# A change to a kernel

A Trainium2 kernel in raw Bass. Each change is traced through the code before it is run; then its result is given, and at the end why.

## The inputs

From the reference program:

~~~python
kernel_name = 'mk_recurrent_d2_jaxref_r8_7cdef3'
~~~

The reference program's inputs, by name, type and shape:

~~~text
L0_attn_batch: float32 [4, 1024, 128]
L0_attn_Wq: float32 [128, 128]
L0_attn_bq: float32 [128]
L0_attn_Wk: float32 [128, 128]
L0_attn_bk: float32 [128]
L0_attn_Wv: float32 [128, 128]
L0_attn_bv: float32 [128]
L0_attn_Wo: float32 [128, 128]
L0_attn_bo: float32 [128]
L0_ffn_ln1_w: float32 [128]
L0_ffn_ln1_b: float32 [128]
L0_ffn_ln2_w: float32 [128]
L0_ffn_ln2_b: float32 [128]
L0_ffn_conv_w: float32 [128, 1, 3]
L0_ffn_attn_w: float32 [128, 384]
L0_ffn_proj_w: float32 [128, 128]
L0_ffn_router_w: float32 [128, 4]
L0_ffn_expert_wv: float32 [4, 128, 1024]
L0_ffn_expert_proj: float32 [4, 512, 128]
L1_attn_w_qkv: float32 [384, 128]
L1_attn_w_proj: float32 [128, 128]
L1_ffn_Wqkv: float32 [6, 128, 3072]
L1_ffn_q_scale: float32 [6, 64]
L1_ffn_k_scale: float32 [6, 64]
L1_ffn_Wo: float32 [6, 1024, 128]
L1_ffn_ln_g: float32 [6, 128]
L1_ffn_ln_b: float32 [6, 128]
L1_ffn_W1: float32 [6, 128, 682]
L1_ffn_b1: float32 [6, 682]
L1_ffn_W2: float32 [6, 341, 128]
L1_ffn_b2: float32 [6, 128]
~~~

## The kernel

This version passes the check below. Parts that the changes do not touch are left out, as marked.

~~~python
from contextlib import ExitStack
from itertools import count
import numpy as np
import concourse.bass as bass
from concourse import mybir
ALU = mybir.AluOpType
ACT = mybir.ActivationFunctionType
# ... lines 8 to 13 stand in the diff
L = 1024
T = B * L
CH = 512
NCH = T // CH
NT = T // P
TILES = L // P
QUAD = 32
EPS = 1e-5
MASKED = -1e30
HEADS = 16
HD = C // HEADS
HG = 4
GROUPS = HEADS // HG
PRODUCTS = ((0, 0), (0, 1), (0, 2), (1, 0), (1, 1), (2, 0))
STACK = len(PRODUCTS) * HD
ROW_HALF = 64
SHIFT_ROW = 32
RING_CA = 3
STACK_LOADS = 16 * (4 * len(PRODUCTS) + 2)
E = 4
DFF = 512
LAYERS = 6
DH = 64
# ... lines 37 to 39 left out
WIN = 32
DI = int(C * 4 * 2 / 3)
DCH = [(o, min(P, DI - o)) for o in range(0, DI, P)]
QK_SCALE = 8.0
LEAST_SQUARE = 1e-24
LENGTH_SCALE = 1024.0
LOG_AND_EXP = "natural_log_exp_and_others"
FIRST_SEM = 150
class Stage:
    def __init__(self, nc, name):
        self.nc, self.name, self.ctx, self.sems = nc, name, ExitStack(), []
    def __enter__(self):
        return self
    def __exit__(self, kind, *rest):
        if kind is None and self.sems:
            self.nc.all_engine_barrier(sems_to_clear=range(FIRST_SEM, FIRST_SEM + len(self.sems)))
        self.ctx.close()
        return False
    def sem(self, name):
        number = FIRST_SEM + len(self.sems)
        self.sems.append(self.ctx.enter_context(self.nc.semaphore(f"{self.name}_{name}", num=number)))
        return self.sems[-1]
    def sb(self, name, shape, dt=F32):
        return self.ctx.enter_context(self.nc.sbuf_tensor(f"{name}_of_{self.name}", shape, dt))
class Chain:
    def __init__(self, eng, sem, n=0):
        self.eng, self.sem, self.n = eng, sem, n
    def __call__(self, ins):
        self.n += 1
        ins.then_inc(self.sem, 1)
        self.eng.wait_ge(self.sem, self.n)
def chunk(c):
    return slice(c * CH, (c + 1) * CH)
def load_constants(nc, pairs):
    with Stage(nc, "load") as st:
        loaded = st.sem("loaded")
        with nc.Block() as block:
            @block.sync
            def _(sp):
                for dst, src in pairs:
                    sp.dma_start(dst, src).then_inc(loaded, 16)
                sp.wait_ge(loaded, 16 * len(pairs))
NORM_GROUPS = (tuple(range(NCH // 2)), tuple(range(NCH // 2, NCH)))
def layernorm(nc, name, ps, k, src, dst, weight=None, bias=None, fetches=(), late_weight=False):
    with Stage(nc, name) as st:
        centred, square = st.sb("centred", [P, NT, P]), st.sb("square", [P, 2, CH])
        total, root = st.sb("total", [P, NT]), st.sb("root", [P, NT])
        turned, kept, squared, spread = (st.sem(n) for n in ("turned", "kept", "squared", "spread"))
        evened, rooted, inverted, scaled = (st.sem(n) for n in ("evened", "rooted", "inverted", "scaled"))
        late_scaled, backs, done = st.sem("late_scaled"), st.sem("backs"), st.sem("done")
# ... lines 90 to 99 left out
        with nc.Block() as block:
            @block.sync
            def _(sp):
                for to, of in fetches:
                    sp.dma_start(to, of).then_inc(fetched, 16)
                if fetches:
                    sp.wait_ge(fetched, 16 * len(fetches))
            @block.gpsimd
            def _(pool):
                for c in by_pool:
                    pool.wait_ge(inverted, 1 + (c in NORM_GROUPS[1]))
                    scale(nc.gpsimd, c).then_inc(scaled, 1)
            @block.tensor
            def _(pe):
                def turn(c):
                    if c >= 4:
                        pe.wait_ge(kept, c - 3)
                    for t in range(4):
                        a = c * CH + t * P
                        last = nc.tensor.matmul(ps[:, c % 4, t * P:(t + 1) * P], src[:, a:a + P], k["centre"][:, :],
                                                start=True, stop=True)
                    last.then_inc(turned, 1)
                def back(c):
# ... lines 123 to 129 left out
                        last = nc.tensor.transpose(ps[:, 4 + c % 4, t * P:(t + 1) * P], centred[:, 4 * c + t, :], k["ident"][:, :])
# ... lines 131 to 199 left out
    b, at = divmod(s, TILES)
    if at in TASKS_AT:
# ... lines 202 to 211 left out
        total, ratio = st.sb("total", [P, TILES]), st.sb("ratio", [P, 2, TILES])
        norm = st.sb("norm", [P, 1])
        task_ready, task_out = st.sem("task_ready"), st.sem("task_out")
        scored, topped, shifted, raised = (st.sem(n) for n in ("scored", "topped", "shifted", "raised"))
        ratios, weighed, turned, turned_out = (st.sem(n) for n in ("ratios", "weighed", "turned", "turned_out"))
        gathered, evened, chain = st.sem("gathered"), st.sem("evened"), st.sem("chain")
# ... lines 218 to 256 left out
                def turn(s):
                    pe.wait_ge(weighed, s + 1)
                    if s:
                        pe.wait_ge(turned_out, s)
                    for j in range(TILES):
                        last = nc.tensor.transpose(ps[:, 4 + j // 4, j % 4 * P:(j % 4 + 1) * P], prob[:, s % 3, j, :],
                                                   k["ident"][:, :])
                    last.then_inc(turned, 1)
                def gather(s):
                    pe.wait_ge(turned_out, s + 1)
                    if s % 4 == 0 and s:
                        pe.wait_ge(evened, s // 4)
                    for j in range(TILES):
                        last = nc.tensor.matmul(ps[:, 6, s % 4 * P:(s % 4 + 1) * P], v[:, s // TILES % 2, j, :],
                                                probT[:, s % 2, j, :], start=j == 0, stop=j == TILES - 1)
                    last.then_inc(gathered, 1)
# ... lines 273 to 305 left out
                def copy_out(s):
                    act.wait_ge(turned, s + 1)
                    if s >= 2:
                        act.wait_ge(gathered, s - 1)
                    nc.scalar.activation(probT[:, s % 2].rearrange("p j q -> p (j q)"),
                                         ps[:, 4:6, :].rearrange("p a n -> p (a n)"), ACT.Copy).then_inc(turned_out, 1)
# ... lines 312 to 370 left out
            def _(pool):
                clear_stacks(pool, nc, cleared, stacks, zeros)
                for s in range(NT):
                    pool.wait_ge(ratios, s + 1)
                    nc.gpsimd.tensor_tensor(prob[:, s % 3], prob[:, s % 3], ratio[:, s % 2].unsqueeze(2)
                                            .to_broadcast([P, TILES, P]), ALU.mult).then_inc(weighed, 1)
def causal_convolution(nc, taps, h, out):
    with Stage(nc, "conv") as st:
        chain = st.sem("chain")
# ... lines 380 to 383 left out
            def _(dve):
                link = Chain(dve, chain)
                link(nc.vector.tensor_scalar(ov, hv, taps[:, 2:3], None, ALU.mult))
                for back in (1, 2):
                    link(nc.vector.scalar_tensor_tensor(out=ov[:, :, back:], in0=hv[:, :, :L - back],
                                                        scalar=taps[:, 2 - back:3 - back], in1=ov[:, :, back:],
                                                        op0=ALU.mult, op1=ALU.add))
def causal_stacks(nc, ctx, name):
    sb = lambda n, shape: ctx.enter_context(nc.sbuf_tensor(f"{n}_of_{name}", shape, BF16))
    return [(sb(f"queries{s}", [P, HG // 2, L]), sb(f"keys{s}", [P, HG // 2, L])) for s in range(RING_CA)], sb("zeros", [2, L])
def clear_stacks(pool, nc, cleared, stacks, zeros):
    link = Chain(pool, cleared)
# ... lines 396 to 399 left out
        for half in (SHIFT_ROW, ROW_HALF + SHIFT_ROW):
# ... lines 401 to 403 left out
    for to, dram, side in zip(stacks[slot], (q_parts, k_parts), range(2)):
# ... lines 405 to 421 left out
        turned, valued = st.sem("turned"), st.sem("valued")
        high, rested, middle, low = (st.sem(n) for n in ("high", "rested", "middle", "low"))
        stored, v_out, fetched = [st.sem(f"stored{n}") for n in range(4)], st.sem("v_out"), st.sem("fetched")
# ... lines 425 to 502 left out
                def add(i):
                    pool.wait_ge(turned, i + 1)
                    pool.wait_ge(bank_used, i + 1)
                    nc.gpsimd.tensor_tensor(value[:, i % 2, :], value[:, i % 2, :], sine[:, i % 2, :], ALU.add).then_inc(valued, 1)
# ... lines 507 to 542 left out
    both = []
# ... lines 544 to 561 left out
def causal_attention(nc, name, ps, k, q_parts, k_parts, totals, inverses, vtok, stacks, zeros, proj, out, residual):
    scale = float(1.0 / np.sqrt(HD))
    with Stage(nc, name) as st:
        prob = st.sb("prob", [P, 2, HG, CH])
        values = st.sb("values", [P, 2, TILES, HG, QUAD])
        summed = st.sb("summed", [P, 2, 2, CH])
# ... lines 568 to 571 left out
        rows = st.sb("rows", [2 * HG, L], BF16)
        cleared, copied = st.sem("cleared"), st.sem("copied")
        loaded, placed = ([st.sem(f"{n}{s}") for s in range(RING_CA)] for n in ("loaded", "placed"))
# ... lines 575 to 577 left out
        scored, raised, weighed, acc_out = (st.sem(n) for n in ("scored", "raised", "weighed", "acc_out"))
# ... lines 579 to 582 left out
        def place_of(n, pieces, width):
            if pieces == 4:
                return pair[:, n % 2, n // 2 * width:(n // 2 + 1) * width]
            return pair[:, n, 0:width] if pieces == 2 else lone[:, 0:width]
        with nc.Block() as block:
# ... lines 588 to 806 left out
            def _(dve):
                pairs, lones = count(), count()
                negate, reduced = Chain(dve, negated), [0, 0]
                def maximum(m):
                    first, pieces = MAXIMA[m % NM]
                    width = strip(first // HG)[2]
                    to = top[:, first // HG:, :].rearrange("p s h -> p (s h)")[:, first % HG:first % HG + pieces]
                    if pieces == 1:
                        n = next(lones)
                        dve.wait_ge(lone_ready, n + 1)
                        nc.vector.reduce_max(to, lone[:, 0:width], AX_X).then_inc(lone_used, 1)
# ... lines 818 to 821 left out
                    if pieces == 2:
                        nc.vector.reduce_max(to, pair[:, :, 0:width], AX_X).then_inc(pair_used, 1)
                    else:
                        nc.vector.reduce_max(to.rearrange("p (j e) -> p e j", e=2),
                                             pair[:, :, 0:2 * width].rearrange("p e (j n) -> p e j n", n=width),
                                             AX_X).then_inc(pair_used, 1)
                    reduced[1] = n + 1
                def make_rows():
                    dve.wait_ge(lone_used, reduced[0])
                    dve.wait_ge(pair_used, reduced[1])
                    half = TILES // 2
# ... lines 833 to 841 left out
                def mix(b, half):
                    n = next(lones)
                    dve.wait_ge(lone_ready, n + 1)
                    at = slice(b * L + half * CH, b * L + (half + 1) * CH)
                    if residual is not None:
                        nc.vector.tensor_tensor(out[:, at], lone[:, :], residual[:, at], ALU.add).then_inc(lone_used, 1)
                    else:
                        nc.vector.tensor_copy(out[:, at], lone[:, :]).then_inc(lone_used, 1)
                    dve.wait_ge(lone_used, n + 1)
                    dve.sem_inc(done, 1)
# ... lines 852 to 872 left out
                        if i == ROWS_UNIT and G + 1 < ALL:
                            make_rows()
                        for slot in range(2):
                            between(G, i, slot)
# ... lines 877 to 896 stand in the diff
                link(nc.vector.tensor_tensor(logits[:, :, :], logits[:, :, :],
                                             best[:, :].unsqueeze(2).to_broadcast([P, NT, E]), ALU.is_equal))
                link(nc.vector.tensor_copy(mask[:, :, 0], logits[:, :, 0]))
                link(nc.vector.tensor_copy(taken[:, :], logits[:, :, 0]))
# ... lines 901 to 1005 stand in the diff
        copied, loaded, scaled = st.sem("copied"), st.sem("loaded"), st.sem("scaled")
        half = C // 2
        xv = x[:, :].rearrange("p (b t) -> p b t", b=B)
        ov = out[:, :].rearrange("p (b t) -> p b t", b=B)
        with nc.Block() as block:
            @block.scalar
            def _(act):
                nc.scalar.activation(out[0:half, :], x[0:half, :], ACT.Copy).then_inc(copied, 1)
                act.wait_ge(copied, 1)
            @block.vector
            def _(dve):
                nc.vector.tensor_copy(ov[half:, :, 1:], xv[half:, :, :L - 1]).then_inc(loaded, 1)
                nc.vector.memset(ov[half:, :, 0:1], 0.0).then_inc(loaded, 1)
                for n in range(4):
                    by = scales[:, n // 2, :].unsqueeze(1).to_broadcast([P, TILES, DH])
                    nc.vector.tensor_tensor(rope[:, n], rope[:, n], by, ALU.mult).then_inc(scaled, 1)
                dve.wait_ge(scaled, 4)
                dve.wait_ge(loaded, 2)
# ... lines 1024 to 1033 left out
def layers(nc, ps, k, w, xs, cur, fetches, w1, w2, b1, small, next_fetches):
    units = [(c, f) for c in range(NCH) for f in range(NCHUNKS)]
    LATE = FIRST_ROOTS[2][0]
    HALF = C // 2
    with Stage(nc, "layer") as st:
# ... lines 1039 to 1047 left out
        top, total = st.sb("top", [P, HEADS]), st.sb("total", [P, 2, HEADS])
# ... lines 1049 to 1053 left out
        q_turned, k_turned, scored = st.sem("q_turned"), st.sem("k_turned"), st.sem("scored")
        p_turned, weighed, projected = st.sem("p_turned"), st.sem("weighed"), st.sem("projected")
        q_squared, k_squared, logged = st.sem("q_squared"), st.sem("k_squared"), st.sem("logged")
        q_out, k_out, raised = st.sem("q_out"), st.sem("k_out"), st.sem("raised")
        p_out, o_out, v_out = st.sem("p_out"), st.sem("o_out"), st.sem("v_out")
        q_parts, k_parts, summed = st.sem("q_parts"), st.sem("k_parts"), st.sem("summed")
        guarded, inverted, topped = st.sem("guarded"), st.sem("inverted"), st.sem("topped")
        shifted, totalled, evened = st.sem("shifted"), st.sem("totalled"), st.sem("evened")
        over, added = st.sem("over"), st.sem("added")
# ... lines 1063 to 1067 left out
        tokens = lambda t: slice(t * P, (t + 1) * P)
        whole = lambda t, at: t[:].rearrange("p s h d -> p (s h d)")[:, at * CH:(at + 2) * CH].rearrange("p (s n) -> p s n", s=2)
        centred = part[:].rearrange("p s q h d -> p (s q h d)").rearrange("p (t n) -> p t n", n=P)
        squares, normed, gate, product = whole(sine, 0), whole(sine, 2), whole(square, 0), whole(square, 2)
        sums, norm_total, norm_root = st.sb("sums", [P, NT]), st.sb("norm_total", [P, NT]), st.sb("norm_root", [P, NT])
        lows, ups, turned, summed_up, centres = (st.sem(n) for n in ("lows", "ups", "turned", "summed_up", "centres"))
        squared, spread, norm_evened, norm_logged, norm_inverted = (st.sem(n) for n in ("squared", "spread", "norm_evened", "norm_logged", "norm_inverted"))
        norm_scaled, backs, outs = (st.sem(n) for n in ("norm_scaled", "backs", "outs"))
        lefts, gates, gelus, gated, net_summed, done = (st.sem(n) for n in ("lefts", "gates", "gelus", "gated", "net_summed", "done"))
# ... lines 1077 to 1079 left out
        def group_of(c):
            return [c in group for group in FIRST_ROOTS].index(True)
# ... lines 1082 to 1084 left out
        for sem, n in (
                (fetched, 16 * FETCHES), (next_in, 16 * NEXT), (q_made, NT), (k_made, NT), (v_made, NT), (q_turned, NT),
                (k_turned, NT), (scored, NT), (p_turned, NT), (weighed, NT), (projected, NT), (q_squared, NT), (k_squared, NT),
                (logged, NT), (q_out, NT), (k_out, NT), (raised, NT), (p_out, NT), (o_out, NT), (v_out, NT), (q_parts, 2 * NT),
                (k_parts, 2 * NT), (summed, 2 * NT), (guarded, NT), (inverted, NT), (topped, NT), (shifted, NT), (totalled, NT),
                (evened, NT), (over, NT), (added, NT), (q_rotated, 2 * NT), (k_rotated, 2 * NT), (q_scaled, NT), (k_scaled, NT),
# ... lines 1091 to 1108 left out
        with nc.Block() as block:
# ... lines 1110 to 1198 left out
                            nc.tensor.matmul(two_banks(SCORE_SLOT)[i * WIN:(i + 1) * WIN, h, :], k["ident_b"][rows, rows],
                                             w["band"][rows, int(t % TILES == 0 and i == 0), :], start=True, stop=False)
# ... lines 1201 to 1254 left out
                def turn(c):
                    reach(pe, l, lows, c + 1)
                    reach(pe, l, ups, c + 1)
                    reach(pe, l, centres, c)
                    for t in range(4):
                        a = c * CH + t * P
                        last = nc.tensor.transpose(ps[:, TURN_BANK, t * P:(t + 1) * P], xs[:, a:a + P], k["ident"][:, :])
                    last.then_inc(turned, 1)
                def back(c):
                    reach(pe, l, norm_scaled, c + 1)
                    reach(pe, l, outs, c)
                    for t in range(4):
                        last = nc.tensor.transpose(ps[:, BACK_BANK, t * P:(t + 1) * P], centred[:, 4 * c + t, :], k["ident"][:, :])
                    last.then_inc(backs, 1)
# ... lines 1269 to 1466 left out
                def add(t):
                    reach(dve, l, projected, t + 1)
                    nc.vector.tensor_tensor(cur[:, tokens(t)], cur[:, tokens(t)], two_banks(OUT_SLOT)[:, 0, 0:P], ALU.add).then_inc(added, 1)
# ... lines 1470 to 1528 left out
            def _(pool):
# ... lines 1530 to 1546 left out
                def up(c, again):
                    if again:
                        reach(pool, l, done, c + 1)
                    a, b = c * CH + (c * CH % L == 0), (c + 1) * CH
                    nc.gpsimd.tensor_copy(xs[HALF:, a:b], cur[HALF:, a - 1:b - 1]).then_inc(ups, 1)
                def norm_scale(c):
                    reach(pool, l, norm_inverted, group_of(c) + 1)
                    nc.gpsimd.tensor_tensor(centred[:, four(c), :], centred[:, four(c), :], norm_root[:, four(c)].unsqueeze(2)
                                            .to_broadcast([P, 4, P]), ALU.mult).then_inc(norm_scaled, 1)
# ... lines 1556 to 1561 left out
                for l in range(LAYERS):
# ... lines 1563 to 1572 left out
                    if l + 1 < LAYERS:
                        reach(pool, l, next_in, 16 * NEXT)
                        for n in range(4):
                            by = w["scales"][:, n // 2, :].unsqueeze(1).to_broadcast([P, TILES, DH])
                            nc.gpsimd.tensor_tensor(w["rope"][:, n], w["rope"][:, n], by, ALU.mult).then_inc(roped, 1)
# ... lines 1578 to 1585 left out
def gate_and_store(nc, ps, x, s, g, out):
    with Stage(nc, "end") as st:
        silus, products, sums, stored = (st.sem(n) for n in ("silus", "products", "sums", "stored"))
        with nc.Block() as block:
            @block.scalar
            def _(act):
                for c in range(NCH):
                    nc.scalar.activation(g[:, chunk(c)], g[:, chunk(c)], ACT.Silu).then_inc(silus, 1)
            @block.vector
            def _(dve):
                for c in range(NCH):
                    dve.wait_ge(silus, c + 1)
                    nc.vector.tensor_tensor(s[:, chunk(c)], s[:, chunk(c)], g[:, chunk(c)], ALU.mult).then_inc(products, 1)
                    dve.wait_ge(products, c + 1)
                    nc.vector.tensor_tensor(x[:, chunk(c)], x[:, chunk(c)], s[:, chunk(c)], ALU.add).then_inc(sums, 1)
            @block.sync
            def _(sp):
                for c in range(NCH):
                    sp.wait_ge(sums, c + 1)
                    sp.dma_start(out[:, chunk(c)], x[:, chunk(c)]).then_inc(stored, 16)
                sp.wait_ge(stored, 16 * NCH)
def build_program(nc, a, out):
    with ExitStack() as whole:
        def buffers(ctx, names):
            return {n: ctx.enter_context(nc.sbuf_tensor("sb_" + n, list(a[n].shape), a[n].dtype)) for n in names}
        def loads(tensors):
            return [(t[:], a[n]) for n, t in tensors.items()]
        ps = whole.enter_context(nc.psum_tensor("ps", [P, 8, CH], F32))
# ... lines 1614 to 1619 stand in the diff
            stacks, zeros = causal_stacks(nc, before, "ca")
            with ExitStack() as ctx:
                w = buffers(ctx, [n for n in a if n.startswith("ta_") and n != "ta_bv"])
                w["ta_bv"] = ctx.enter_context(nc.sbuf_tensor("sb_ta_bv", [P, P], F32))
# ... lines 1624 to 1628 left out
            with ExitStack() as ctx:
                vtok = ctx.enter_context(nc.sbuf_tensor("vtok0", [P, NT, P], F32))
                w = buffers(ctx, ["cq", "ck", "cv", "cqs", "cks", "cproj", "taps", "ln1"])
                with ExitStack() as inner:
                    h, mixed = (inner.enter_context(nc.sbuf_tensor(n, [P, T], F32)) for n in ("h0", "h_mixed"))
                    tables = buffers(inner, ["cos", "sin"])
                    layernorm(nc, "ln1", ps, k, cur, h, w["ln1"][:, 0:1], w["ln1"][:, 1:2], loads(w) + loads(tables), True)
                    causal_convolution(nc, w["taps"], h, mixed)
                    causal_inputs(nc, "ci0", ps, mixed, dict(q=w["cq"], k=w["ck"], v=w["cv"], q_swapped=w["cqs"],
                                                             k_swapped=w["cks"]), tables, q_parts, k_parts, vtok, stacks, zeros)
# ... lines 1639 to 1649 stand in the diff
                layernorm(nc, "ln3", ps, k, x, cur, fetches=loads(w))
                causal_inputs(nc, "ci1", ps, cur, dict(q=w["dq"], k=w["dk"], v=w["dv"]), None, q_parts, k_parts, vtok, stacks, zeros)
                causal_attention(nc, "ca1", ps, k, q_parts, k_parts, totals, inverses, vtok, stacks, zeros, w["dproj"], s, None)
        with ExitStack() as ctx:
            sb = lambda n, shape, dt=F32: ctx.enter_context(nc.sbuf_tensor(n, shape, dt))
# ... lines 1655 to 1669 left out
def constants():
    f, bf = np.float32, mybir.dt.np(BF16)
    c = {"ident": np.eye(P, dtype=f), "ident_b": np.eye(P).astype(bf), "centre": (np.eye(P) - 1.0 / C).astype(f)}
    at = np.arange(P)
    after = np.where(at[None, :] > at[:, None], MASKED, 0).astype(bf)
    in_half = lambda m: np.ascontiguousarray(np.tile(m.reshape(2, ROW_HALF, P).transpose(1, 0, 2), (2, 1, 1)))
    c["ident_2"], c["after_q2"], c["after_k2"] = in_half(c["ident_b"]), in_half(after), in_half(after.T)
    q, key = at % WIN, np.arange(DH) - WIN
# ... lines 1678 to 1683 stand in the diff
    c["cos"] = np.tile(np.cos(angle), (HEADS, 1)).astype(f)
    c["sin"] = np.tile(np.sin(angle) * sign, (HEADS, 1)).astype(f)
    half = np.arange(0, DH, 2, dtype=f)
    inv = (f(1.0) / f(10000.0) ** (half / f(DH))).astype(f)
# ... lines 1688 to 1697 left out
def lay_out(i):
    A = np.ascontiguousarray
    col = lambda v: A(v[:, None])
# ... lines 1701 to 1749 left out
~~~

## The check

Each version is built for the chip and then run in the instruction-level simulator with its race detector on. The run must end, and the outputs must be finite and agree with the reference within bounds. A version can fail by a data race, a semaphore race, a deadlock, NaN or inf, wrong values, a read of memory that it has not written, or a refusal by the build. The simulator fills memory that was never written with NaN and refuses most reads of bytes that still belong to an earlier tile.

## Change 1, to the kernel above

~~~diff
--- before.py
+++ after.py
@@ -8,6 +8,7 @@
 AX_X = mybir.AxisListType.X
 F32 = mybir.dt.float32
 BF16 = mybir.dt.bfloat16
+I32 = mybir.dt.int32
 P = 128
 C = 128
 B = 4
@@ -877,20 +878,244 @@
                 for step in FINISH.values():
                     finish(B - 1, *step)
                 dve.wait_ge(done, 2 * B)
-def route(nc, ps, router, h, mask):
-    with Stage(nc, "route") as st:
+HALVES = 2
+HALF_TILES = NT // HALVES
+BLOCKS = HALF_TILES + E - 1
+LOADS = tuple((o, min(4, BLOCKS - o)) for o in range(0, BLOCKS, 4))
+SLOTS = HALVES * BLOCKS
+RANK, BASE, ALIKE, ONE = slice(0, P), slice(P, 2 * P), slice(2 * P, 2 * P + HALVES * E), slice(2 * P + HALVES * E, 2 * P + HALVES * E + 1)
+FCH = DFF // P
+JOIN_AT = {BLOCKS + 7 + 4 * c: c for c in range(3)}
+JOIN_BY = {c: j for j, c in JOIN_AT.items()}
+def dispatched_experts(nc, ps, k, w, wv, wp, h, xa, s, x, sorted_in, sorted_out):
+    table, counted = w["dispatch"], w["counting"]
+    with Stage(nc, "moe") as st:
         logits, best, taken = st.sb("logits", [P, NT, E]), st.sb("best", [P, NT]), st.sb("taken", [P, NT])
-        scored, chain = st.sem("scored"), st.sem("chain")
+        mask, counts = st.sb("mask", [P, NT, E], BF16), st.sb("counts", [P, 1], BF16)
+        over = st.sb("over", [P, HALVES * E, HALF_TILES])
+        needed, starts, first_row = (st.sb(n, [P, HALVES, E]) for n in ("needed", "starts", "first_row"))
+        place, row = st.sb("place", [P, HALVES, HALF_TILES, E]), st.sb("row", [P, NT])
+        row_index = st.sb("row_index", [P, NT], I32)
+        reached, expert = st.sb("reached", [1, HALVES, BLOCKS, E - 1]), st.sb("expert", [1, SLOTS])
+        expert_index = st.sb("expert_index", [1, SLOTS], I32)
+        tokens, answers = st.sb("tokens", [P, NT, P]), st.sb("answers", [P, NT, P])
+        block_in, block_t = st.sb("block_in", [P, BLOCKS, P]), st.sb("block_t", [P, 2, 4, P])
+        block_out = st.sb("block_out", [P, 2, 4, P])
+        gate, act_v, act_t, total = (st.sb(n, [P, 2, CH]) for n in ("gate", "gated", "gated_t", "total"))
+        scored, masked, ranked, counted_up, chain = (st.sem(n) for n in ("scored", "masked", "ranked", "counted_up", "chain"))
+        turned, copied, rows_ready, experts_ready = (st.sem(n) for n in ("turned", "copied", "rows_ready", "experts_ready"))
+        scattered = [st.sem(f"scattered{g}") for g in range(HALVES)]
+        loaded = [st.sem(f"loaded{n}") for n in range(len(LOADS))]
+        block_turned, block_copied = st.sem("block_turned"), st.sem("block_copied")
+        gates, silus, gated, summed = (st.sem(n) for n in ("gates", "silus", "gated", "summed"))
+        act_turned, act_copied = st.sem("act_turned"), st.sem("act_copied")
+        out_copied, stored = st.sem("out_copied"), [st.sem(f"stored{n}") for n in range(2)]
+        answered = [st.sem(f"answered{c}") for c in range(NCH)]
+        backs, joined, raised, scaled, added = (st.sem(n) for n in ("backs", "joined", "raised", "scaled", "added"))
+        groups = [(g, n) for g in range(HALVES) for n in range(len(LOADS))]
+        PER_HALF = len(LOADS)
+        def group_of(j):
+            return j // BLOCKS * PER_HALF + j % BLOCKS // 4
+        def place_of(j):
+            return j % BLOCKS % 4
+        def last_of_group(j):
+            o, n = LOADS[j % BLOCKS // 4]
+            return j % BLOCKS == o + n - 1
+        def joined_before(q):
+            return sum(group_of(j) + 1 < q for j in JOIN_AT)
         with nc.Block() as block:
+            @block.sync
+            def _(sp):
+                def load(q):
+                    g, n = groups[q]
+                    o, size = LOADS[n]
+                    if n == 0:
+                        sp.wait_ge(scattered[g], 16 * HALF_TILES)
+                    if g:
+                        sp.wait_ge(block_turned, (g - 1) * PER_HALF + n + 1)
+                    rows = slice(o * P, (o + size) * P)
+                    sp.dma_start(block_in[:, o:o + size, :], sorted_in[g][rows, :].rearrange("(b p) c -> p b c", p=P))\
+                        .then_inc(loaded[n], 16)
+                def store(q):
+                    g, n = groups[q]
+                    o, size = LOADS[n]
+                    rows = slice(o * P, (o + size) * P)
+                    sp.wait_ge(out_copied, q + 1)
+                    sp.dma_start(sorted_out[g][rows, :].rearrange("(b p) c -> p b c", p=P), block_out[:, q % 2, 0:size, :])\
+                        .then_inc(stored[q % 2], 16)
+                for n in range(PER_HALF):
+                    load(n)
+                for q in range(len(groups)):
+                    store(q)
+                    if q < PER_HALF:
+                        load(PER_HALF + q)
+                for n in range(2):
+                    sp.wait_ge(stored[n], 16 * len(range(n, len(groups), 2)))
+            @block.gpsimd
+            def _(pool):
+                def scatter(t):
+                    pool.wait_ge(copied, t // 4 + 1)
+                    nc.gpsimd.indirect_dma_start(sorted_in[t // HALF_TILES][:, :], bass.IndirectOffsetOnAxis(ap=row_index[:, t:t + 1], axis=0),
+                                                 tokens[:, t, :], None).then_inc(scattered[t // HALF_TILES], 16)
+                def gather(t):
+                    nc.gpsimd.indirect_dma_start(answers[:, t, :], None, sorted_out[t // HALF_TILES][:, :],
+                                                 bass.IndirectOffsetOnAxis(ap=row_index[:, t:t + 1], axis=0))\
+                        .then_inc(answered[t // 4], 16)
+                pool.wait_ge(rows_ready, 1)
+                for t in range(NT):
+                    scatter(t)
+                for g in range(HALVES):
+                    for n in range(2):
+                        pool.wait_ge(stored[n], 16 * len(range(n, (g + 1) * PER_HALF, 2)))
+                    for t in range(g * HALF_TILES, (g + 1) * HALF_TILES):
+                        gather(t)
+                for c in range(NCH):
+                    pool.wait_ge(answered[c], 16 * 4)
             @block.tensor
             def _(pe):
+                def turn(c):
+                    if c >= 4:
+                        pe.wait_ge(copied, c - 3)
+                    for t in range(4 * c, 4 * c + 4):
+                        last = nc.tensor.transpose(ps[:, 2 + c % 4, t % 4 * P:(t % 4 + 1) * P], h[:, t * P:(t + 1) * P], k["ident"][:, :])
+                    last.then_inc(turned, 1)
+                def turn_block(q):
+                    g, n = groups[q]
+                    pe.wait_ge(loaded[n], 16 * (g + 1))
+                    if q:
+                        pe.wait_ge(block_copied, q)
+                    if joined_before(q):
+                        pe.wait_ge(joined, joined_before(q))
+                    o, size = LOADS[n]
+                    for i in range(size):
+                        last = nc.tensor.transpose(ps[:, 4, i * P:(i + 1) * P], block_in[:, o + i, :], k["ident"][:, :])
+                    last.then_inc(block_turned, 1)
+                def up(j, e):
+                    pe.wait_ge(block_copied, group_of(j) + 1)
+                    if j >= 2:
+                        pe.wait_ge(gated, j - 1)
+                    of = block_t[:, group_of(j) % 2, place_of(j), :]
+                    for side in range(2):
+                        last = nc.tensor.matmul(ps[:, 2 * side + j % 2, :], of, wv[:, bass.ds(e, 1), side * DFF:(side + 1) * DFF]
+                                                .rearrange("p a n -> p (a n)"), start=True, stop=True)
+                    last.then_inc(gates, 1)
+                def turn_act(j):
+                    pe.wait_ge(gated, j + 1)
+                    if j:
+                        pe.wait_ge(act_copied, j)
+                    for f in range(FCH):
+                        last = nc.tensor.transpose(ps[:, 5, f * P:(f + 1) * P], act_v[:, j % 2, f * P:(f + 1) * P], k["ident"][:, :])
+                    last.then_inc(act_turned, 1)
+                def down(j, e):
+                    pe.wait_ge(act_copied, j + 1)
+                    q = group_of(j)
+                    if place_of(j) == 0 and q >= 2:
+                        pe.wait_ge(out_copied, q - 1)
+                    for f in range(FCH):
+                        last = nc.tensor.matmul(ps[:, 6 + q % 2, place_of(j) * P:(place_of(j) + 1) * P], act_t[:, j % 2, f * P:(f + 1) * P],
+                                                wp[:, bass.ds(e, 1), f, :].rearrange("p a n -> p (a n)"), start=f == 0, stop=f == FCH - 1)
+                    last.then_inc(summed, 1)
+                def back(c):
+                    pe.wait_ge(answered[c], 16 * 4)
+                    if c < len(JOIN_AT):
+                        pe.wait_ge(block_copied, group_of(JOIN_BY[c]) + 2)
+                    if c:
+                        pe.wait_ge(joined, c)
+                    for t in range(4 * c, 4 * c + 4):
+                        last = nc.tensor.transpose(ps[:, 4, t % 4 * P:(t % 4 + 1) * P], answers[:, t, :], k["ident"][:, :])
+                    last.then_inc(backs, 1)
                 for t in range(NT):
-                    last = nc.tensor.matmul(ps[:, 0, t * E:(t + 1) * E], h[:, t * P:(t + 1) * P], router[:, :],
-                                            start=True, stop=True)
+                    last = nc.tensor.matmul(ps[:, 0, t * E:(t + 1) * E], h[:, t * P:(t + 1) * P], w["router"][:, :], start=True, stop=True)
                 last.then_inc(scored, 1)
+                for c in range(NCH):
+                    turn(c)
+                pe.wait_ge(masked, 1)
+                flat = mask[:, :, :].rearrange("p t e -> p (t e)")
+                nc.tensor.matmul(ps[:, 6, 0:1], flat, table[:, ONE], start=True, stop=True).then_inc(ranked, 1)
+                nc.tensor.matmul(ps[:, 1, 0:P], table[:, RANK], flat, start=True, stop=False)
+                pe.wait_ge(counted_up, 1)
+                nc.tensor.matmul(ps[:, 7, 0:HALVES * E], counts[:, :].to_broadcast([P, P]), table[:, ALIKE], start=True, stop=True)\
+                    .then_inc(ranked, 1)
+                nc.tensor.matmul(ps[:, 1, 0:P], counts[:, :].to_broadcast([P, P]), table[:, BASE], start=False, stop=True)\
+                    .then_inc(ranked, 1)
+                pe.wait_ge(experts_ready, 1)
+                pe.wait_ge(copied, NCH)
+                turn_block(0)
+                at = {}
+                for j in range(SLOTS + 2):
+                    if j < SLOTS:
+                        at[j] = nc.tensor.value_load(expert_index[0:1, j:j + 1], min_val=0, max_val=E - 1)
+                        up(j, at[j])
+                        if place_of(j) == 1 and group_of(j) + 1 < len(groups):
+                            turn_block(group_of(j) + 1)
+                    if 0 <= j - 1 < SLOTS:
+                        turn_act(j - 1)
+                    if j - 2 >= 0:
+                        down(j - 2, at.pop(j - 2))
+                    if j in JOIN_AT:
+                        back(JOIN_AT[j])
+                for c in range(len(JOIN_AT), NCH):
+                    back(c)
+            @block.scalar
+            def _(act):
+                def copy(c):
+                    act.wait_ge(turned, c + 1)
+                    nc.scalar.activation(tokens[:, 4 * c:4 * c + 4, :], ps[:, 2 + c % 4, :].rearrange("p (t n) -> p t n", n=P),
+                                         ACT.Copy).then_inc(copied, 1)
+                def copy_block(q):
+                    size = LOADS[groups[q][1]][1]
+                    act.wait_ge(block_turned, q + 1)
+                    if q >= 2:
+                        act.wait_ge(gates, sum(LOADS[n][1] for _, n in groups[:q - 1]))
+                    nc.scalar.activation(block_t[:, q % 2, 0:size, :], ps[:, 4, 0:size * P].rearrange("p (t n) -> p t n", n=P),
+                                         ACT.Copy).then_inc(block_copied, 1)
+                def copy_act(j):
+                    act.wait_ge(act_turned, j + 1)
+                    if j >= 2:
+                        act.wait_ge(summed, j - 1)
+                    nc.scalar.activation(act_t[:, j % 2, :], ps[:, 5, :], ACT.Copy).then_inc(act_copied, 1)
+                def copy_out(q):
+                    size = LOADS[groups[q][1]][1]
+                    act.wait_ge(summed, sum(LOADS[n][1] for _, n in groups[:q + 1]))
+                    if q >= 2:
+                        act.wait_ge(stored[q % 2], 16 * (q // 2))
+                    nc.scalar.activation(block_out[:, q % 2, 0:size, :], ps[:, 6 + q % 2, 0:size * P].rearrange("p (t n) -> p t n", n=P),
+                                         ACT.Copy).then_inc(out_copied, 1)
+                def raise_total(c):
+                    act.wait_ge(joined, c + 1)
+                    nc.scalar.activation(total[:, c % 2, :], total[:, c % 2, :], ACT.Silu).then_inc(raised, 1)
+                for c in range(NCH):
+                    copy(c)
+                copy_block(0)
+                for j in range(SLOTS + 2):
+                    if j < SLOTS:
+                        act.wait_ge(gates, j + 1)
+                        if j >= 2:
+                            act.wait_ge(gated, j - 1)
+                        nc.scalar.activation(gate[:, j % 2, :], ps[:, j % 2, :], ACT.Silu).then_inc(silus, 1)
+                        if place_of(j) == 1 and group_of(j) + 1 < len(groups):
+                            copy_block(group_of(j) + 1)
+                    if 0 <= j - 1 < SLOTS:
+                        copy_act(j - 1)
+                    if j >= 2 and last_of_group(j - 2):
+                        copy_out(group_of(j - 2))
+                    if j in JOIN_AT:
+                        raise_total(JOIN_AT[j])
+                for c in range(len(JOIN_AT), NCH):
+                    raise_total(c)
             @block.vector
             def _(dve):
                 link = Chain(dve, chain)
+                def join(c):
+                    dve.wait_ge(backs, c + 1)
+                    if c >= 2:
+                        dve.wait_ge(added, c - 1)
+                    nc.vector.tensor_tensor(total[:, c % 2, :], xa[:, chunk(c)], ps[:, 5, :], ALU.add).then_inc(joined, 1)
+                def add(c):
+                    dve.wait_ge(raised, c + 1)
+                    nc.vector.tensor_tensor(total[:, c % 2, :], total[:, c % 2, :], s[:, chunk(c)], ALU.mult).then_inc(scaled, 1)
+                    dve.wait_ge(scaled, c + 1)
+                    nc.vector.tensor_tensor(x[:, chunk(c)], x[:, chunk(c)], total[:, c % 2, :], ALU.add).then_inc(added, 1)
                 dve.wait_ge(scored, 1)
                 link(nc.vector.tensor_copy(logits[:, :, :], ps[:, 0, 0:NT * E].rearrange("p (t e) -> p t e", e=E)))
                 link(nc.vector.reduce_max(best[:, :], logits[:, :, :], AX_X))
@@ -901,105 +1126,46 @@
                 for e in range(1, E):
                     link(nc.vector.tensor_tensor(mask[:, :, e], logits[:, :, e], taken[:, :], ALU.is_gt))
                     link(nc.vector.tensor_tensor(taken[:, :], taken[:, :], logits[:, :, e], ALU.max))
-def experts(nc, ps, k, wv, wp, h, mask, xa, s, x):
-    FCH = DFF // P
-    units = [(c, e, f) for c in range(NCH) for e in range(E) for f in range(FCH)]
-    PER = E * FCH
-    with Stage(nc, "moe") as st:
-        own = st.sb("own", [P, 2, E, CH])
-        gate, act_v, total = (st.sb(n, [P, 2, CH]) for n in ("gate", "gated", "total"))
-        spread, masked, gates, vals = (st.sem(n) for n in ("spread", "masked", "gates", "vals"))
-        silus, gated, summed = (st.sem(n) for n in ("silus", "gated", "summed"))
-        joined, raised, scaled, added = (st.sem(n) for n in ("joined", "raised", "scaled", "added"))
-        def mask_at(u):
-            c, e, f = units[u]
-            return E * (c + 1) + e if f == 1 and c + 1 < NCH else None
-        def total_at(u):
-            c, left = divmod(u, PER)
-            return c - 1 if left == 2 and c else None
-        with nc.Block() as block:
-            @block.tensor
-            def _(pe):
-                def spread_mask(n):
-                    c, e = divmod(n, E)
-                    if n >= 2:
-                        pe.wait_ge(masked, n - 1)
-                    for t in range(4):
-                        col = mask[:, c * 4 + t:c * 4 + t + 1, e]
-                        last = nc.tensor.matmul(ps[:, 6 + n % 2, t * P:(t + 1) * P], col.to_broadcast([P, P]),
-                                                k["ident_b"][:, :], start=True, stop=True)
-                    last.then_inc(spread, 1)
-                def down(u):
-                    c, e, f = units[u]
-                    pe.wait_ge(gated, u + 1)
-                    if u % PER == 0 and c >= 2:
-                        pe.wait_ge(joined, c - 1)
-                    nc.tensor.matmul(ps[:, 4 + c % 2, :], wp[:, e, f, :], act_v[:, u % 2, :], start=u % PER == 0,
-                                     stop=u % PER == PER - 1).then_inc(summed, 1)
-                for e in range(E):
-                    spread_mask(e)
-                for u, (c, e, f) in enumerate(units):
-                    if f == 0:
-                        pe.wait_ge(masked, E * c + e + 1)
-                    if u >= 2:
-                        pe.wait_ge(gated, u - 1)
-                    nc.tensor.matmul(ps[:, u % 2, :], wv[:, e, f * P:(f + 1) * P], own[:, c % 2, e, :],
-                                     start=True, stop=True).then_inc(gates, 1)
-                    nc.tensor.matmul(ps[:, 2 + u % 2, :], wv[:, e, DFF + f * P:DFF + (f + 1) * P], own[:, c % 2, e, :],
-                                     start=True, stop=True).then_inc(vals, 1)
-                    if mask_at(u):
-                        spread_mask(mask_at(u))
-                    if u:
-                        down(u - 1)
-                down(len(units) - 1)
-            @block.scalar
-            def _(act):
-                def raise_total(c):
-                    act.wait_ge(joined, c + 1)
-                    nc.scalar.activation(total[:, c % 2, :], total[:, c % 2, :], ACT.Silu).then_inc(raised, 1)
-                for u in range(len(units)):
-                    act.wait_ge(gates, u + 1)
-                    if u >= 2:
-                        act.wait_ge(gated, u - 1)
-                    nc.scalar.activation(gate[:, u % 2, :], ps[:, u % 2, :], ACT.Silu).then_inc(silus, 1)
-                    if total_at(u) is not None:
-                        raise_total(total_at(u))
-                raise_total(NCH - 1)
-            @block.vector
-            def _(dve):
-                def mask_tokens(n):
-                    c, e = divmod(n, E)
-                    dve.wait_ge(spread, n + 1)
-                    nc.vector.tensor_tensor(own[:, c % 2, e, :], h[:, chunk(c)], ps[:, 6 + n % 2, :],
-                                            ALU.mult).then_inc(masked, 1)
-                def join(c):
-                    dve.wait_ge(summed, PER * (c + 1))
-                    if c >= 2:
-                        dve.wait_ge(added, c - 1)
-                    nc.vector.tensor_tensor(total[:, c % 2, :], xa[:, chunk(c)], ps[:, 4 + c % 2, :],
-                                            ALU.add).then_inc(joined, 1)
-                for e in range(E):
-                    mask_tokens(e)
-                for u in range(len(units)):
-                    dve.wait_ge(silus, u + 1)
-                    dve.wait_ge(vals, u + 1)
-                    if u >= 2:
-                        dve.wait_ge(summed, u - 1)
-                    nc.vector.tensor_tensor(act_v[:, u % 2, :], gate[:, u % 2, :], ps[:, 2 + u % 2, :],
-                                            ALU.mult).then_inc(gated, 1)
-                    if mask_at(u):
-                        mask_tokens(mask_at(u))
-                    if total_at(u) is not None:
-                        join(total_at(u))
-                join(NCH - 1)
-            @block.gpsimd
-            def _(pool):
-                for c in range(NCH):
-                    pool.wait_ge(raised, c + 1)
-                    nc.gpsimd.tensor_tensor(total[:, c % 2, :], total[:, c % 2, :], s[:, chunk(c)], ALU.mult).then_inc(scaled, 1)
-                    pool.wait_ge(scaled, c + 1)
-                    nc.gpsimd.tensor_tensor(x[:, chunk(c)], x[:, chunk(c)], total[:, c % 2, :], ALU.add).then_inc(added, 1)
-                pool.wait_ge(added, NCH)
+                dve.sem_inc(masked, 1)
+                dve.wait_ge(ranked, 1)
+                nc.vector.tensor_copy(counts[:, :], ps[:, 6, 0:1]).then_inc(counted_up, 1)
+                dve.wait_ge(ranked, 2)
+                link(nc.vector.tensor_copy(needed[:, :, :], ps[:, 7, 0:HALVES * E].rearrange("p (g e) -> p g e", e=E)))
+                flat = needed[:, :, :].rearrange("p g e -> p (g e)")
+                link(nc.vector.tensor_tensor(over[:, :, :], flat.unsqueeze(2).to_broadcast([P, HALVES * E, HALF_TILES]),
+                                             counted[:, 0:HALF_TILES].unsqueeze(1).to_broadcast([P, HALVES * E, HALF_TILES]), ALU.is_gt))
+                link(nc.vector.reduce_sum(flat, over[:, :, :], AX_X))
+                link(nc.vector.memset(starts[:, :, 0], 0.0))
+                for e in range(1, E):
+                    link(nc.vector.tensor_tensor(starts[:, :, e], starts[:, :, e - 1], needed[:, :, e - 1], ALU.add))
+                link(nc.vector.tensor_scalar(first_row[:, :, :], starts[:, :, :], float(P), None, ALU.mult))
+                dve.wait_ge(ranked, 3)
+                link(nc.vector.tensor_tensor(place[:, :, :, :], ps[:, 1, 0:P].rearrange("p (g t e) -> p g t e", g=HALVES, e=E),
+                                             first_row[:, :, :].unsqueeze(2).to_broadcast([P, HALVES, HALF_TILES, E]), ALU.add))
+                places = place[:, :, :, :].rearrange("p g t e -> p (g t) e")
+                link(nc.vector.tensor_tensor(places, places, mask[:, :, :], ALU.mult))
+                link(nc.vector.reduce_sum(row[:, :], places, AX_X))
+                nc.vector.tensor_copy(row_index[:, :], row[:, :]).then_inc(rows_ready, 1)
+                for g in range(HALVES):
+                    blocks = counted[0:1, HALF_TILES:HALF_TILES + BLOCKS]
+                    link(nc.vector.tensor_tensor(reached[:, g, :, :], blocks.unsqueeze(2).to_broadcast([1, BLOCKS, E - 1]),
+                                                 starts[0:1, g, 1:].unsqueeze(1).to_broadcast([1, BLOCKS, E - 1]), ALU.is_ge))
+                link(nc.vector.reduce_sum(expert[:, :], reached[:, :, :, :].rearrange("p g b e -> p (g b) e"), AX_X))
+                nc.vector.tensor_copy(expert_index[:, :], expert[:, :]).then_inc(experts_ready, 1)
+                for j in range(SLOTS):
+                    dve.wait_ge(silus, j + 1)
+                    dve.wait_ge(gates, j + 1)
+                    if j >= 2:
+                        dve.wait_ge(act_turned, j - 1)
+                    nc.vector.tensor_tensor(act_v[:, j % 2, :], gate[:, j % 2, :], ps[:, 2 + j % 2, :], ALU.mult).then_inc(gated, 1)
+                    if j in JOIN_AT:
+                        join(JOIN_AT[j])
+                    if j - 1 in JOIN_AT:
+                        add(JOIN_AT[j - 1])
+                for c in range(len(JOIN_AT), NCH):
+                    join(c)
+                    add(c)
+                dve.wait_ge(added, NCH)
 NCHUNKS = len(DCH)
 def shift_tokens(nc, x, out, rope, scales):
     with Stage(nc, "shift") as st:
@@ -1614,6 +1780,8 @@
         k = buffers(whole, CONSTANTS)
         x, s, cur = (whole.enter_context(nc.sbuf_tensor(n, [P, T], F32)) for n in ("x", "s", "cur"))
         q_parts, k_parts = (nc.dram_tensor(n, [3, C, T], BF16).ap() for n in ("q_parts", "k_parts"))
+        sorted_in, sorted_out = ([nc.dram_tensor(f"{n}{g}", [BLOCKS * P, C], F32).ap() for g in range(HALVES)]
+                                 for n in ("sorted_in", "sorted_out"))
         totals, inverses = (nc.dram_tensor(n, [HEADS, L], F32).ap() for n in ("totals", "inverses"))
         with ExitStack() as before:
             k = dict(k, **buffers(before, CAUSAL))
@@ -1639,11 +1807,11 @@
                 causal_attention(nc, "ca0", ps, k, q_parts, k_parts, totals, inverses, vtok, stacks, zeros, w["cproj"], cur, cur)
             with ExitStack() as ctx:
                 h = ctx.enter_context(nc.sbuf_tensor("h1", [P, T], F32))
-                mask = ctx.enter_context(nc.sbuf_tensor("mask", [P, NT, E], BF16))
-                w = buffers(ctx, ["wv", "wp", "router", "ln2"])
-                layernorm(nc, "ln2", ps, k, cur, h, w["ln2"][:, 0:1], w["ln2"][:, 1:2], loads(w), True)
-                route(nc, ps, w["router"], h, mask)
-                experts(nc, ps, k, w["wv"], w["wp"], h, mask, cur, s, x)
+                w = buffers(ctx, ["wv", "wp", "router", "ln2", "dispatch", "counting"])
+                clear = [(to.rearrange("(b p) c -> b p c", p=P), a["blank"].unsqueeze(0).to_broadcast([BLOCKS, P, P]))
+                         for to in sorted_in]
+                layernorm(nc, "ln2", ps, k, cur, h, w["ln2"][:, 0:1], w["ln2"][:, 1:2], loads(w) + clear, True)
+                dispatched_experts(nc, ps, k, w, w["wv"], w["wp"], h, cur, s, x, sorted_in, sorted_out)
             with ExitStack() as ctx:
                 vtok = ctx.enter_context(nc.sbuf_tensor("vtok1", [P, NT, P], F32))
                 w = buffers(ctx, ["dq", "dk", "dv", "dproj"])
@@ -1678,6 +1846,15 @@
     seen = (key[None, :] <= q[:, None]) & (key[None, :] >= q[:, None] - WIN)
     band = np.stack([seen, seen & (key >= 0)[None, :]], 1)
     c["band"] = np.tile(np.where(band, 0, MASKED)[:, :, None, :], (1, 1, PAIRS, 1)).reshape(P, 2, CH).astype(bf)
+    tile, expert = np.divmod(np.arange(NT * E), E)
+    half = tile // HALF_TILES
+    alike = (half[:, None] == half[None, :]) & (expert[:, None] == expert[None, :])
+    sums = np.zeros((P, HALVES * E), bool)
+    sums[np.arange(P), half * E + expert] = True
+    c["dispatch"] = np.concatenate([at[:, None] < at[None, :], alike & (tile[:, None] < tile[None, :]), sums, np.ones((P, 1), bool)], 1).astype(bf)
+    counting = np.concatenate([np.arange(HALF_TILES) * P, np.arange(BLOCKS)]).astype(f)
+    c["counting"] = np.tile(counting, (P, 1))
+    c["blank"] = np.zeros((P, P), f)
     inv = (1.0 / f(10000.0) ** (np.arange(0, HD, 2, dtype=f) / HD)).astype(f)
     angle = np.tile(np.arange(L, dtype=f)[None, :] * inv[:, None], (2, 1))
     sign = np.repeat(np.array([-1, 1], f), HD // 2)[:, None]
~~~

### Trace

1. The hunks in order.
 - `I32` is added.
 - `route` and `experts` go. `dispatched_experts` replaces them, with one Stage of 40 semaphores (150 to 189), new SBUF tiles, all eight PSUM banks and indirect DMAs.
 - `sorted_in` and `sorted_out` are added as DRAM tensors, two halves of `[BLOCKS * P, C]`.
 - The caller adds `dispatch` and `counting` to `w`, passes `clear` pairs through the `fetches` of `ln2`, and calls the new function.
 - `constants` gains `dispatch`, `counting` and `blank`.

2. Sizes. NT=32, HALF_TILES=16, BLOCKS=19, and LOADS are (0,4),(4,4),(8,4),(12,4),(16,3). SLOTS=38, with 10 groups, and JOIN_AT is {26:0, 30:1, 34:2}. In SBUF, `tokens` and `answers` take 16 KiB each, `block_in` 9.5, `block_t` and `block_out` 4 each, and the four `[P,2,CH]` tiles 16. That is about 66 KiB, beside 48 for `x`, `s`, `cur`, 16 for `h1`, roughly 24 for weights (if fp32) and 26 for the stacks. The total is near 185 KiB plus constants, against about 208, so space is not the worry. How `a` and CONSTANTS are filled is left out.

3. DRAM initialisation. `clear` writes all 19 blocks of each `sorted_in` from `blank`, and layernorm ends its sync block with `sp.wait_ge(fetched, 16 * len(fetches))`. The stage exit barrier follows, so a scatter cannot meet the clear. Padding rows read as zeros. `sorted_out` is written by `store` for every group before `gather` reads it, since pool waits on `stored[0]` 48 and `stored[1]` 32 for half 0.

4. Can a later store satisfy those waits? Store 6 needs `out_copied` 7, and `copy_out(6)` waits `stored[0]` at 16*3=48. Store 5 needs `stored[1]` at 32 through `copy_out(5)`. Two stores never share an unfinished count. `loaded[n]` is used twice; the second load waits `block_turned` n+1, which itself followed `loaded[n]` at 16. No semaphore race here.

5. Routing arithmetic. The first matmul has `flat` stationary and ONE moving: out[te] is the count, at most 128, exact in bf16. RANK gives earlier tokens of the tile and BASE adds earlier tiles of the same half and expert. `over` counts t with count > 128t, which is the ceiling. Each half has at most 16+3=19 blocks, so rows stay below 2432. Between the two bank 1 matmuls (start=True, then start=False) only bank 7 is written, so accumulation holds. `place` reads bank 1 after `ranked` 3, and `up` starts only after `experts_ready`, which follows that read through linked waits.

6. Banks at the start. `turn(c)` writes 2 + c%4; for c=4 it waits `copied` 1 and for c=7 `copied` 4. Counts and totals use 6 and 7, read before `experts_ready`. PE then waits `copied` 8 before `turn_block(0)`. Banks 2 to 5 are free at that point.

7. The main loop, first trips. At j=0 PE issues `up(0)` to banks 0 and 2; at j=1 `up(1)` goes to 1 and 3, then `turn_block(1)` goes to bank 4 after `block_copied` 1, and `turn_act(0)` goes to bank 5 after `gated` 1. At j=2 `up(2)` waits `gated` 1, and `down(0)` waits `act_copied` 1 and writes bank 6. `copy_act(j)` reads bank 5, and `turn_act(j)` waits `act_copied` j before rewriting it. That pair is ordered in both directions.

8. Middle trip and hang check. At j=17 (group 4, place 1) `turn_block(5)` needs load 5, issued after store 0. `copy_out(0)` comes at ACT step 5, when j-2=3 is the last of group 0. At j=26 `back(0)` needs `answered[0]`, hence stores 0 to 4; `copy_out(4)` runs at ACT step 20. It also needs `block_copied` 8, supplied at step 24. `turn_block(8)` at j=28 waits `joined` 1. DVE's `join(0)` needs only `backs` 1 and ACT's `raise_total(0)` only `joined` 1, so no cycle appears.

9. Which bank carries the answers back? The PE line is `nc.tensor.transpose(ps[:, 4, t % 4 * P:(t % 4 + 1) * P], answers[:, t, :], k["ident"][:, :])`. The waits around it, `block_copied` before and `joined_before` in `turn_block`, guard bank 4. The consumer, however, is `nc.vector.tensor_tensor(total[:, c % 2, :], xa[:, chunk(c)], ps[:, 5, :], ALU.add)`. It reads bank 5, the bank of `turn_act`. `backs` therefore announces data that `join` does not read.

10. Is the bank 5 read ordered against PE's next write there? After `back(0)` at j=26, PE goes to j=27:
 - `up(27)` (group 7) waits `block_copied` 8 and `gated` 26, both already met.
 - Place 0 issues no `turn_block`.
 - `turn_act(26)` waits `gated` 27 and `act_copied` 26. The increment of `gated` to 27 is DVE's multiply for j=26, issued before `join(0)`. `act_copied` 26 comes from `copy_act(25)`, which ACT issues before `raise_total(0)`.

 Neither wait mentions `joined`. PE may write bank 5 while DVE reads all 512 columns of it.

11. The ACT side. `copy_act(25)` reads bank 5 at ACT step 26 after `act_turned` 26. `join(0)` waits only `backs` 1; `back(0)` on PE follows `down(24)`, which waits `act_copied` 25, not 26. So the ACT read and DVE read of bank 5 are unordered too. The Trainium skill's page on PSUM says two engines on one bank and quadrant collide, reads against reads included, and gives wrong data. For c=1 and c=2, at j=30 and 34, the same holds with `turn_act(30)` and `turn_act(34)`.

12. Does anything close this? `joined` is awaited by PE only in `turn_block` and in `back(c)` for c≥1. At j=28 `turn_block(8)` awaits `joined` 1, which is after `turn_act(26)` in PE's queue. Nothing closes it. For c=3 to 7 no further `turn_act` is issued, and `join` then reads the leftover transposed activations of slot 37: finite, but not the experts' output. Values would thus be wrong as well.

13. Remaining places, briefly. `total` reuse waits `added` c-1; `gate` waits `gated`; `block_t` waits `gates` for the group two back; `down` at place 0 waits `out_copied` q-1. `value_load` on PE follows `experts_ready`, and three values are live at most. `row_index` is read after `rows_ready`.

14. Weighing. The bank mismatch yields two faults. Bank 5 is read by DVE with no order against PE's `turn_act(26)` write, which a race detector meets at the first join, j=26. Wrong sums appear only when outputs are compared. The race is a missing order, present on every schedule, and it comes earlier. The forecast is a data race on PSUM bank 5, with wrong values as the second choice.

Verdict before the run: it fails with a data race (chance of passing: 2 in 100).

### Result

The version failed with a data race.

~~~text
PsumBankConflict: PSUM bank conflict (core 0): DVE READ(ps) and the earlier PE WRITE(ps) both use PSUM bank 5, partitions 0-31, and nothing orders them: the earlier instruction is PE instruction #5743 and engine DVE is only synchronized with PE instructions through #5737.
Prior Instruction I-14085 :  PE Matmult out=[dt.float32@ps_set+2944:[[4096, 128], [1, 128]]] in=[dt.float32@sb_ident_set:[[128, 128], [1, 128]], dt.float32@gated_of_moe_set+384:[[1024, 128], [1, 128]]] start_tensor_calc=True stop_tensor_calc=True is_transpose=True tile_size=(128, 128) tile_position=(0, 0)  update:S[moe_act_turned]++1
Current Instruction I-15320 : DVE TensorTensor wait:S[moe_backs]>=1 out=[dt.float32@total_of_moe_set:[[1024, 128], [1, 512]]] in=[dt.float32@cur_set:[[4096, 128], [1, 512]], dt.float32@ps_set+2560:[[4096, 128], [1, 512]]] op=AluOpType.add  update:S[moe_joined]++1
~~~

## Trying a fix

Step 9 found it. `ps_set+2560` is `join(0)` reading bank 5; #5737 ends `back(0)`, #5738 and #5739 are `up(27)`, and #5743, at `ps_set+2944`, is the fourth transpose of `turn_act(26)`. `join` must read bank 4, which `backs` and `joined` already guard.

~~~diff
--- before.py
+++ after.py
@@ -1111,5 +1111,5 @@
                     if c >= 2:
                         dve.wait_ge(added, c - 1)
-                    nc.vector.tensor_tensor(total[:, c % 2, :], xa[:, chunk(c)], ps[:, 5, :], ALU.add).then_inc(joined, 1)
+                    nc.vector.tensor_tensor(total[:, c % 2, :], xa[:, chunk(c)], ps[:, 4, :], ALU.add).then_inc(joined, 1)
                 def add(c):
                     dve.wait_ge(raised, c + 1)
~~~

`join(c)` now reads what `back(c)` wrote. `turn_block(8)` waits for `joined` 1, `turn_block(9)` for 2, and each later `back(c)` for `joined` c, so every rewrite of bank 4 follows the read. Earlier ACT reads of bank 4 are covered by `block_copied` 8, 9 and 10. No count or space changes. The risk left is a fault in the gathers or the routing values that the race stopped the run from reaching. Chance of passing: 91 in 100.

The patched version stopped with an error in the simulator.

~~~text
RuntimeError: Attempt to update semaphore #159 ln3_backs but it's being used by a software dma
~~~

### A second try, on top of the first

The run shows the bank 5 fault gone and another that it hid. Counting `dispatched_experts` from `FIRST_SEM` 150 puts `scored` at 150 and `scattered0` at 159; in `layernorm` the tenth name, `backs`, is 159 too. `scatter` hands 159 to `indirect_dma_start` on GpSimd, a software DMA. The stage exit cleared it, yet `ln3` may not increment it from a compute engine. The Trainium skill's DMA page asks for a semaphore dedicated to DMA. The same slip stands at `scattered1`, 160, which is `done` in `ln3`, and at `answered`, 177 to 184, which the many semaphores of `layer` very likely reach. The repair needs ten numbers that no other stage takes. Moving `FIRST_SEM` to 160 reserves 150 to 159 for them, and the exit still clears them in one range.

~~~diff
--- before.py
+++ after.py
@@ -46,13 +46,13 @@
 LENGTH_SCALE = 1024.0
 LOG_AND_EXP = "natural_log_exp_and_others"
-FIRST_SEM = 150
+FIRST_SEM = 160
 class Stage:
     def __init__(self, nc, name):
-        self.nc, self.name, self.ctx, self.sems = nc, name, ExitStack(), []
+        self.nc, self.name, self.ctx, self.sems, self.soft = nc, name, ExitStack(), [], []
     def __enter__(self):
         return self
     def __exit__(self, kind, *rest):
         if kind is None and self.sems:
-            self.nc.all_engine_barrier(sems_to_clear=range(FIRST_SEM, FIRST_SEM + len(self.sems)))
+            self.nc.all_engine_barrier(sems_to_clear=range(FIRST_SEM - len(self.soft), FIRST_SEM + len(self.sems)))
         self.ctx.close()
         return False
@@ -61,4 +61,8 @@
         self.sems.append(self.ctx.enter_context(self.nc.semaphore(f"{self.name}_{name}", num=number)))
         return self.sems[-1]
+    def soft_sem(self, name):
+        number = FIRST_SEM - 1 - len(self.soft)
+        self.soft.append(self.ctx.enter_context(self.nc.semaphore(f"{self.name}_{name}", num=number)))
+        return self.soft[-1]
     def sb(self, name, shape, dt=F32):
         return self.ctx.enter_context(self.nc.sbuf_tensor(f"{name}_of_{self.name}", shape, dt))
@@ -905,5 +909,5 @@
         scored, masked, ranked, counted_up, chain = (st.sem(n) for n in ("scored", "masked", "ranked", "counted_up", "chain"))
         turned, copied, rows_ready, experts_ready = (st.sem(n) for n in ("turned", "copied", "rows_ready", "experts_ready"))
-        scattered = [st.sem(f"scattered{g}") for g in range(HALVES)]
+        scattered = [st.soft_sem(f"scattered{g}") for g in range(HALVES)]
         loaded = [st.sem(f"loaded{n}") for n in range(len(LOADS))]
         block_turned, block_copied = st.sem("block_turned"), st.sem("block_copied")
@@ -911,5 +915,5 @@
         act_turned, act_copied = st.sem("act_turned"), st.sem("act_copied")
         out_copied, stored = st.sem("out_copied"), [st.sem(f"stored{n}") for n in range(2)]
-        answered = [st.sem(f"answered{c}") for c in range(NCH)]
+        answered = [st.soft_sem(f"answered{c}") for c in range(NCH)]
         backs, joined, raised, scaled, added = (st.sem(n) for n in ("backs", "joined", "raised", "scaled", "added"))
         groups = [(g, n) for g in range(HALVES) for n in range(len(LOADS))]
~~~

The ten semaphores of the indirect DMAs take 159 down to 150 and no other stage takes those, so no compute engine increments them later. `dispatched_experts` keeps 30 others, 160 to 189. `layer` moves up by ten; its printed names suggest about sixty, below 256, though lines are left out. The remaining risks are that count, a number the tools reserve, and a fault in later stages that have not yet run. Chance of passing: 77 in 100.

The patched version passed the check.

The patched version passes, so `join` on bank 4 and the ten reserved numbers suffice in the simulator; it was not run on a chip. The bank fault is cured. For the refusal, the second patch only renumbers semaphores and widens the clearing range. Neither patch adds a wait. Every other stage gives up 150 to 159. That is more than the repair needs: `ln2` also has `backs` at 159 in the unpatched numbering and ran before the scatter without a refusal, so with each stage exit clearing its numbers only later updates matter. That `layer` reaches 177 to 184 follows from its printed lines: they make 45 semaphores in one Stage, which at a start of 150 reach at least 194. Which of them fall on those numbers rests on left-out lines. No run tested alone the move of `answered` or the move of `scattered1`.

## Why change 1 failed

Two rules decide the case. The first is the simulator's: a PSUM bank and quadrant that two engines use must be ordered between them. Before the change, `down` wrote and `join` read the same `4 + c % 2`, and `down` waited for `joined` before it reused that bank. A chip would be harmed by the first fault: the Trainium skill's PSUM page says that collisions raise an error and that colliding reads mostly get wrong data, and bank 5 holds activations, not answers.

The second is also the simulator's: a stage exit that only clears a number used by a software DMA does not free it for a later update by a compute instruction. The removed `route` and `experts` issued no DMA, so the numbers that they shared with later stages carried no such mark. The run shows the refusal, not what a chip would do with a cleared semaphore.

The trace in hindsight. The forecast was right about the first fault, and steps 9 and 10 decided it.

The wrong values of step 12 were not run, and the unordered ACT and DVE reads of bank 5 in step 11 were not what the run reported. The patched version has neither, since `join` no longer touches bank 5.

The second fault was missed. Step 1 counts the 40 semaphores and names the indirect DMAs, but no step compares their numbers with those of the stages that follow. Step 4 looks for semaphore races only inside the new stage.

Step 2's space total rested on constants left out; the build settles that doubt. The pass of the patched version supports the routing and hang checks of steps 5 and 8, in the simulator.

To carry over. When a change adds a hand-off between two engines through PSUM, compare the bank index in the producing line with that in the consuming line, and check that the waits around both guard that same bank. When it adds a software DMA whose semaphore numbers a stage exit only clears, check also that no later stage updates those numbers.
